# A change to a kernel

A Trainium2 kernel in raw Bass. Each change is traced through the code before it is run; then its result is given, and at the end why.

## The inputs

The reference program's inputs, by name, type and shape:

~~~text
L0_attn_x: float32 [2, 2048, 128]
L0_attn_wq: float32 [128, 1024]
L0_attn_wk_down: float32 [128, 64]
L0_attn_wv_down: float32 [128, 64]
L0_attn_wk_up: float32 [32, 128]
L0_attn_wv_up: float32 [32, 128]
L0_attn_wo: float32 [1024, 128]
L0_ffn_w1_w: float32 [512, 128]
L0_ffn_w1_s: float32 [512]
L0_ffn_w2_w: float32 [512, 128]
L0_ffn_w2_s: float32 [512]
L0_ffn_h1_w: float32 [512, 512]
L0_ffn_h1_s: float32 [512]
L0_ffn_h2_w: float32 [512, 512]
L0_ffn_h2_s: float32 [512]
L0_ffn_w3_w: float32 [128, 512]
L0_ffn_w3_s: float32 [128]
~~~

## The kernel

This version passes the check below. Parts that the changes do not touch are left out, as marked.

~~~python
import numpy as np
import concourse.bass as bass
from concourse import mybir
from contextlib import ExitStack
F32 = mybir.dt.float32
F32R = mybir.dt.float32r
BF16 = mybir.dt.bfloat16
F16 = mybir.dt.float16
ALU = mybir.AluOpType
ACT = mybir.ActivationFunctionType
AX = mybir.AxisListType
ds = bass.ds
P = 128
BATCH, SEQ, DM = 2, 2048, 128
TOK = BATCH * SEQ
HEADS, KV, HD, LAT = 8, 2, 128, 32
REP = HEADS // KV
HID = 512
FFN_W, FFN_COLS = {}, 0
for _name, _in, _out in (("w1", DM, HID), ("w2", DM, HID), ("h1", HID, HID), ("h2", HID, HID), ("w3", HID, DM)):
    FFN_W[_name] = (FFN_COLS, _in // 128, _out)
    FFN_COLS += _in // 128 * _out
EPS = 1e-5
GT = 512
TPG = GT // P
GROUPS = TOK // GT
QG = SEQ // GT
KT = SEQ // P
VW = LAT + 1
VPARTS = 3
# ... lines 31 to 36 left out
class Chain:
    def __init__(self, eng, sem, base=0):
        self.eng, self.sem, self.base, self.n = eng, sem, base, 0
    def __call__(self, ins):
# ... lines 41 to 47 stand in the diff
    with ExitStack() as keep:
        sb = lambda name, shape, dt: keep.enter_context(nc.sbuf_tensor(name, shape, dt))
        W = {}
        W["ident"] = sb("ident", [P, P], F32)
        W["identb"] = sb("identb", [P, P], BF16)
# ... lines 53 to 68 stand in the diff
        sem = lambda name: ctx.enter_context(nc.semaphore(name))
        psum = lambda name, shape: ctx.enter_context(nc.psum_tensor(name, shape, F32))
# ... lines 71 to 73 left out
        wvu_pad = sb("wvu_pad", [P, REP, REP, LAT], F32)
# ... lines 75 to 81 stand in the diff
        rstd = [sb(f"rstd{u}", [P, TPG], F32) for u in range(2)]
        xn = [sb(f"xn{u}", [P, TPG, DM], F32) for u in range(2)]
# ... lines 84 to 91 left out
        held = sb("held", [P, 1], F32)
# ... lines 93 to 96 left out
        psA = psum("psA", [P, KV, P])
        psW = psum("psW", [P, KV, P])
# ... lines 99 to 105 stand in the diff
        t_ready = sem("t_ready")
# ... lines 107 to 110 left out
        hi_ready = sem("hi_ready")
        lo_ready = sem("lo_ready")
        v_ready = sem("v_ready")
        vf_ready = sem("vf_ready")
        stored = [sem(f"stored{u}") for u in range(2)]
# ... lines 116 to 127 stand in the diff
                sp.dma_start(wvd_sb[:, :], wvd).then_inc(w_loaded, 16)
                sp.dma_start(wo_sb[:, :, :], wo.rearrange("(h d) m -> d h m", d=HD)).then_inc(w_loaded, 16)
# ... lines 130 to 139 stand in the diff
                    for u in range(2):
                        tok = ds(sp.snap((2 * i + u) * GT), GT)
                        tiles = ds(sp.snap((2 * i + u) * TPG), TPG)
                        sp.wait_ge(lo_ready, 3 * (2 * i + u + 2))
                        for c in range(KV):
                            sp.dma_start(q_dram[1, c * P:(c + 1) * P, tok], ql[u][:, c, :].bitcast(F32))\
                              .then_inc(stored[u], 16)
                            sp.dma_start(q_dram[0, c * P:(c + 1) * P, tok], qh[u][:, c, :].bitcast(F32))\
                              .then_inc(stored[u], 16)
                        sp.dma_start(k_dram[0, :, tok], kh[u][:, :].bitcast(F32)).then_inc(stored[u], 16)
                        sp.dma_start(k_dram[1, :, tok], kl[u][:, :].bitcast(F32)).then_inc(stored[u], 16)
                        sp.wait_ge(v_ready, 2 * i + u + 1)
# ... lines 152 to 164 stand in the diff
                pool.affine_select(out=W["ident"][:, :], in_=W["ident"][:, :], compare_op=ALU.not_equal, fill=1.0,
                                   base=0, pattern=[[-1, P]], channel_multiplier=1).then_inc(p1, 1)
                pool.wait_ge(p1, 2)
                pool.tensor_copy(W["identb"][:, :], W["ident"][:, :]).then_inc(consts, 1)
                def rstd_of(j, u):
                    pool.wait_ge(mv_ready, j + 1)
                    pool.tensor_tensor(ve[u][:, :], mv[u][:, :, 1], W["eps"][:, :], ALU.add).then_inc(p1, 1)
                    pool.wait_ge(p1, 2 + j + 1)
                    pool.tensor_tensor(rstd[u][:, :], ve[u][:, :], W["mhalf"][:, :], ALU.pow).then_inc(rstd_ready, 1)
                rstd_of(0, 0)
                with pool.Fori(0, GROUPS // 2) as i:
                    for u in range(2):
# ... lines 177 to 180 left out
                        part = [vp[u][:, :, :, VW * n:VW * n + LAT] for n in range(VPARTS)]
# ... lines 182 to 188 left out
            def _(act):
# ... lines 190 to 193 left out
                act.activation(W["wo_eff"][:, :, :], psW[:, :, :], ACT.Copy).then_inc(w_ready, 1)
                with act.Fori(0, GROUPS // 2) as i:
                    for u in range(2):
# ... lines 197 to 204 stand in the diff
                        for c in range(KV):
                            act.wait_ge(proj_ready, 4 * j + 2 + c)
                            act.activation(qh[u][:, c, :], psQ[c][:, :], ACT.Copy).then_inc(hi_ready, 1)
# ... lines 208 to 211 left out
            def _(dve):
# ... lines 213 to 217 left out
                dve.wait_ge(d1, 4)
# ... lines 219 to 228 stand in the diff
                    for t in range(TPG):
                        last = dve.bn_aggr(mv[u][:, t, :], bst[u][:, t, :])
                    last.then_inc(mv_ready, 1)
                def normalise(j, u):
# ... lines 233 to 241 stand in the diff
                    for u in range(2):
# ... lines 243 to 253 left out
            def _(pe):
# ... lines 255 to 288 left out
NP_BUF = 5
# ... lines 290 to 296 stand in the diff
        self.tiles, at = [], 0
        for kt in (first, first + 1):
# ... lines 299 to 302 left out
        self.first = first == 0
        self.last = first + 2 == TPG * (self.g + 1)
PAIRS = [Pair(job, first) for job in range(JOBS) for first in range(0, TPG * (job % QG + 1), 2)]
STEPS = len(PAIRS)
# ... lines 307 to 321 left out
def rest_columns(k):
    width = PAIRS[k % STEPS].width
    cut = int(width * POOL_SHARE) // 64 * 64
    return slice(0, cut), slice(cut, width)
def ended(p):
# ... lines 327 to 333 stand in the diff
        psum = lambda name, shape: ctx.enter_context(nc.psum_tensor(name, shape, F32))
        qs = [sb(f"qs{e}", [P, SEQ], F32R) for e in range(BATCH)]
        ks = [sb(f"ks{e}", [P, SEQ], F32R) for e in range(BATCH)]
# ... lines 337 to 354 left out
        v_loaded = [sem(f"v_loaded{e}") for e in range(BATCH)]
# ... lines 356 to 362 stand in the diff
        nmax_ready = sem("nmax_ready")
# ... lines 364 to 393 left out
        with nc.Block() as block:
            @block.sync
            def _(sp):
                def load_qk(h, e):
# ... lines 398 to 401 left out
                    for n, part in enumerate((0, 1, 0)):
                        sp.dma_start(ks[e][n * LAT:(n + 1) * LAT, :].bitcast(F32),
                                     k_dram[part, ds(h // REP * LAT, LAT), tok]).then_inc(qk_loaded[e], 16)
# ... lines 405 to 415 stand in the diff
                        sp.wait_ge(pv_done, FREE_P + h * STEPS + STEPS // BATCH * (e + 1))
                        load_v(h + 1, e)
            @block.gpsimd
            def _(pool):
# ... lines 420 to 429 left out
                def body(h, last):
                    for p in range(STEPS):
                        k = pair_at(p + LAG, last)
                        if k is not None:
                            take_rest(pool, k, h * STEPS + k, rest_columns(k)[0], rest_pool)
# ... lines 435 to 441 stand in the diff
            @block.scalar
            def _(act):
                act.sem_inc(exp_done, FREE_ST)
# ... lines 445 to 456 left out
                def body(h, last):
                    for p in range(STEPS + 1):
                        if p < STEPS and (k := pair_at(p + LAG, last)) is not None:
                            exponentials(k, h * STEPS + k)
                        for job, number in turns(p, h, last):
                            mrow(job, number)
                        if (job := ended(p)) is not None:
                            act.wait_ge(pv_done, FREE_P + h * STEPS + p + 1)
# ... lines 465 to 471 stand in the diff
                    mrow(job, job)
# ... lines 473 to 476 left out
            def _(dve):
# ... lines 478 to 517 left out
                def body(h, last):
                    for p in range(STEPS + 1):
                        for n in share(p, last):
                            maximum(n, h)
                        if p < STEPS:
                            k = pair_at(p + LAG - 1, last)
                            if k is not None:
# ... lines 525 to 530 stand in the diff
                    take_rest(dve, k, k, rest_columns(k)[1], rest_dve)
                heads(body)(dve)
            @block.tensor
            def _(pe):
                pe.sem_inc(pv_done, FREE_P)
                def scores_q(n, h):
# ... lines 537 to 542 left out
                    bank = s_max[n % 2]
# ... lines 544 to 597 left out
                def body(h, last):
                    turned = len(PRE_TURNS) + h * JOBS
                    for p in range(STEPS + 1):
                        chunks = share(p, last)
                        if chunks:
                            scores_q(chunks[0], h)
                        if p < STEPS and (k := pair_at(p + LAG, last)) is not None:
                            scores_k(k, h * STEPS + k, h)
                        for n in chunks[1:]:
                            scores_q(n, h)
                        if (job := ended(p - 1)) is not None:
                            turn_sums(job, h * JOBS + job, turned)
                        for _, number in turns(p, h, last):
                            turn_maxima(number, h * JOBS + ended_before(p))
                            turned = turned + 1
                        if p < STEPS:
                            multiply(p, h)
# ... lines 615 to 619 left out
                        turn_maxima(CHUNKS[n - TURN][0], 0)
# ... lines 621 to 634 stand in the diff
        mv = {n: sb(f"f_mv_{n}", [P, TPG, 2], F32) for n in "abo"}
# ... lines 636 to 658 stand in the diff
        rs = {n: sem(f"rstd_{n}") for n in "abo"}
        pc = {n: sem(f"pool_{n}") for n in "abo"}
# ... lines 661 to 672 stand in the diff
                    body(i, 2 * i + u, u)
# ... lines 674 to 735 stand in the diff
                            act.wait_ge(prod_done, MT * j + m - 1)
                        act.activation(sg[m % 2][:, :], ring[2 * m % 4][:, :], ACT.Silu, scale=W["s1"][:, m:m + 1])\
                           .then_inc(silu_done, 1)
# ... lines 739 to 833 stand in the diff
                                             start=(c == 0), stop=(c == KV - 1))
                    last.then_inc(ao_ready, 1)
                def n_turn(j):
                    pe.wait_ge(xn_ready, j + 1)
# ... lines 838 to 892 stand in the diff
    import concourse.bacc as bacc
# ... lines 894 to 905 stand in the diff
    aps = {n: nc.dram_tensor("in_" + n, a.shape, F32, kind="ExternalInput").ap() for n, a in ins.items()}
# ... lines 907 to 910 left out
~~~

## The check

Each version is built for the chip and then run in the instruction-level simulator with its race detector on. The run must end, and the outputs must be finite and agree with the reference within bounds. A version can fail by a data race, a semaphore race, a deadlock, NaN or inf, wrong values, a read of memory that it has not written, or a refusal by the build. The simulator fills memory that was never written with NaN and refuses most reads of bytes that still belong to an earlier tile. The race detector takes semaphore waits and drains, with what follows from them, as order. Queue order serves between TensorE's matmuls and transposes, except in the row-tile case below; on another engine it does not order a compute instruction's write after an earlier compute instruction's read, whatever the distance. It also counts as data races, when nothing orders them, two engines on one PSUM bank and 32-partition quadrant, reads included; two matmuls from different row tiles of one tiling mode into one bank and quadrant; and two Pool instructions in which different Q7 cores both read or both write the same 16 partitions, the cores being counted from each operand's start partition. A wait on an engine's compute instruction covers its earlier compute instructions. Most reads of SBUF or PSUM bytes last written under another tensor's name are refused, padding included.

## Change 1, to the kernel above

~~~diff
--- before.py
+++ after.py
@@ -41,7 +41,7 @@
         self.n += 1
         ins.then_inc(self.sem, 1)
         self.eng.wait_ge(self.sem, self.base + self.n)
-def layer(nc, x, wqT, wkd, wvd, wkuT, wvuT, wo, w1T, w2T, h1T, h2T, w3T, s1, s2, sh1, sh2, s3, out):
+def layer(nc, x, wqT, wkd, wvd, wkuT, wvuT, wo, ffn_w, s1, s2, sh1, sh2, s3, out):
     q_dram = nc.dram_tensor("q_parts", [2, HEADS * LAT, TOK], F32, kind="Internal").ap()
     k_dram = nc.dram_tensor("k_parts", [2, KV * LAT, TOK], F32, kind="Internal").ap()
     v_dram = nc.dram_tensor("v_parts", [P, KV, TOK // P, VC], BF16, kind="Internal").ap()
@@ -53,16 +53,20 @@
         W["mhalf"] = sb("mhalf", [P, TPG], F32)
         W["eps"] = sb("eps", [P, TPG], F32)
         W["wo_eff"] = sb("wo_eff", [P, KV, DM], F32)
-        for n, dt in (("raw", F32), ("hi", F32R), ("lo", F32R)):
-            W["w_" + n] = sb("ffn_w_" + n, [P, FFN_COLS], dt)
+        W["w_hi"] = sb("ffn_w_hi", [P, FFN_COLS], F32R)
+        W["w_lo"] = sb("ffn_w_lo", [P, FFN_COLS], F32R)
+        W["w_raw"] = sb("ffn_w_raw", [P, FFN_COLS // HEADS], F32)
+        W["w_cut"] = sb("ffn_w_cut", [P, FFN_COLS // HEADS], F32)
+        W["ones"] = sb("ones", [P, 1], F32)
+        W["x"] = sb("x_all", [P, TOK // P, DM], F32)
         W["s1"], W["s2"], W["sh1"], W["sh2"] = (sb("scale_" + n, [P, 4], F32) for n in ("w1", "w2", "h1", "h2"))
         W["s3"] = sb("scale_w3", [P, 1], F32)
         W["y"] = sb("y_lat", [P, BATCH * KT, HEADS * LAT], F32)
-        prepare(nc, W, x, wqT, wkd, wvd, wkuT, wvuT, wo, w1T, w2T, h1T, h2T, w3T, s1, s2, sh1, sh2, s3,
+        prepare(nc, W, x, wqT, wkd, wvd, wkuT, wvuT, wo, ffn_w, s1, s2, sh1, sh2, s3,
                 q_dram, k_dram, v_dram)
-        attend(nc, W, q_dram, k_dram, v_dram)
-        finish(nc, W, x, out)
-def prepare(nc, W, x, wqT, wkd, wvd, wkuT, wvuT, wo, w1T, w2T, h1T, h2T, w3T, s1, s2, sh1, sh2, s3,
+        attend(nc, W, ffn_w, q_dram, k_dram, v_dram)
+        finish(nc, W, out)
+def prepare(nc, W, x, wqT, wkd, wvd, wkuT, wvuT, wo, ffn_w, s1, s2, sh1, sh2, s3,
             q_dram, k_dram, v_dram):
     with ExitStack() as ctx:
         sb = lambda name, shape, dt: ctx.enter_context(nc.sbuf_tensor(name, shape, dt))
@@ -75,7 +79,6 @@
         wkd_sb = sb("wkd_sb", [P, KV * LAT], F32)
         wvd_sb = sb("wvd_sb", [P, KV * LAT], F32)
         q_w = sb("q_w", [P, KV, P], F32)
-        xs = [sb(f"xs{u}", [P, TPG, DM], F32) for u in range(2)]
         bst = [sb(f"bst{u}", [P, TPG, 6], F32) for u in range(2)]
         mv = [sb(f"mv{u}", [P, TPG, 2], F32) for u in range(2)]
         ve = [sb(f"ve{u}", [P, TPG], F32) for u in range(2)]
@@ -99,7 +102,7 @@
         w_loaded = sem("w_loaded")
         ffn_loaded = sem("ffn_loaded")
         consts = sem("consts")
-        x_loaded = [sem(f"x_loaded{u}") for u in range(2)]
+        x_loaded = sem("x_loaded")
         mv_ready = sem("mv_ready")
         rstd_ready = sem("rstd_ready")
         xn_ready = sem("xn_ready")
@@ -116,12 +119,16 @@
         d1 = sem("dve_chain")
         p1 = sem("pool_chain")
         v_chain = sem("v_chain")
+        X_LOADS = 4
+        XT = TOK // P // X_LOADS
+        def load_x(sp, n):
+            tiles = slice(n * XT, (n + 1) * XT)
+            sp.dma_start(W["x"][:, tiles, :], x[n * XT * P:(n + 1) * XT * P, :].rearrange("(t p) d -> p t d", p=P))\
+              .then_inc(x_loaded, 16)
         with nc.Block() as block:
             @block.sync
             def _(sp):
-                for j in range(2):
-                    sp.dma_start(xs[j][:, :, :], x[j * GT:(j + 1) * GT, :].rearrange("(t p) d -> p t d", p=P))\
-                      .then_inc(x_loaded[j], 16)
+                load_x(sp, 0)
                 sp.dma_start(wq_sb[:, :, :], wqT.rearrange("(h d) m -> d h m", d=HD)).then_inc(w_loaded, 16)
                 sp.dma_start(wku[:, :], wkuT).then_inc(w_loaded, 16)
                 sp.dma_start(wkd_sb[:, :], wkd).then_inc(w_loaded, 16)
@@ -130,10 +137,8 @@
                 sp.wait_ge(consts, 1)
                 for r in range(REP):
                     sp.dma_start(wvu_pad[:, r, r, :], wvuT).then_inc(w_loaded, 16)
-                for n, w in zip(FFN_W, (w1T, w2T, h1T, h2T, w3T)):
-                    at, k, m = FFN_W[n]
-                    sp.dma_start(W["w_raw"][:, at:at + k * m].rearrange("p (k m) -> p k m", k=k),
-                                 w.rearrange("(k p) m -> p k m", p=P)).then_inc(ffn_loaded, 16)
+                for n in range(1, X_LOADS):
+                    load_x(sp, n)
                 for n, s in (("s1", s1), ("s2", s2), ("sh1", sh1), ("sh2", sh2), ("s3", s3)):
                     sp.dma_start(W[n][:, :], s).then_inc(ffn_loaded, 16)
                 with sp.Fori(0, GROUPS // 2) as i:
@@ -152,13 +157,14 @@
                         sp.dma_start(v_dram[:, :, tiles, :], vp[u][:, :, :, :]).then_inc(stored[u], 16)
                 for u in range(2):
                     sp.wait_ge(stored[u], STORES * 16 * (GROUPS // 2 + 1))
-                    sp.wait_ge(x_loaded[u], 16 * (GROUPS // 2 + 1))
-                sp.wait_ge(ffn_loaded, 16 * 10)
+                sp.wait_ge(ffn_loaded, 16 * 5)
             @block.gpsimd
             def _(pool):
                 pool.memset(wvu_pad[:, :, :, :], 0.0).then_inc(consts, 1)
                 pool.memset(W["mhalf"][:, :], -0.5)
                 pool.memset(W["eps"][:, :], EPS)
+                pool.memset(W["ones"][:, :], 1.0)
+                pool.memset(W["w_cut"][:, :], 0.0)
                 pool.memset(zeros[:, :, :, :], 0.0)
                 pool.memset(W["ident"][:, :], 0.0).then_inc(p1, 1)
                 pool.wait_ge(p1, 1)
@@ -197,8 +203,6 @@
                         j = 2 * i + u
                         act.wait_ge(t_ready, j + 1)
                         act.activation(xnT[u][:, :], psT[:, :], ACT.Copy).then_inc(xnT_ready, 1)
-                        act.dma_start(xs[u][:, :, :], x[ds((j + 2) % GROUPS * GT, GT), :]
-                                      .rearrange("(t p) d -> p t d", p=P)).then_inc(x_loaded[u], 16)
                         act.wait_ge(stored[u], STORES * 16 * (i + 1))
                         act.wait_ge(proj_ready, 4 * j + 1)
                         act.activation(kh[u][:, :], psK[0:KV * LAT, :], ACT.Copy).then_inc(hi_ready, 1)
@@ -219,10 +223,11 @@
                 for u in range(2):
                     dve.sem_inc(stored[u], STORES * 16)
                 dve.sem_inc(lo_ready, 3)
+                def x_tile(j, t):
+                    return W["x"][:, ds(j % GROUPS * TPG + t, 1), :].rearrange("p o d -> p (o d)")
                 def moments(j, i, u):
-                    dve.wait_ge(x_loaded[u], 16 * (i + 1))
-                    for t in range(TPG):
-                        last = dve.bn_stats(bst[u][:, t, :], xs[u][:, t, :])
+                    for t in range(TPG):
+                        last = dve.bn_stats(bst[u][:, t, :], x_tile(j, t))
                     last.then_inc(d1, 1)
                     dve.wait_ge(d1, 4 + j + 1)
                     dve.memset(held[:, :], 0.0)
@@ -233,9 +238,10 @@
                     dve.wait_ge(mv_ready, j + 1)
                     dve.wait_ge(rstd_ready, j + 1)
                     for t in range(TPG):
-                        last = dve.tensor_scalar(xn[u][:, t, :], xs[u][:, t, :], mv[u][:, t, 0:1],
+                        last = dve.tensor_scalar(xn[u][:, t, :], x_tile(j, t), mv[u][:, t, 0:1],
                                                  rstd[u][:, t:t + 1], ALU.subtract, ALU.mult)
                     last.then_inc(xn_ready, 1)
+                dve.wait_ge(x_loaded, 16 * X_LOADS)
                 moments(0, 0, 0)
                 normalise(0, 0)
                 with dve.Fori(0, GROUPS // 2) as i:
@@ -290,7 +296,7 @@
 JOBS = BATCH * QG
 LEAD = 28
 TURN = 2
-POOL_SHARE = 0.75
+POOL_SHARE = 0.88
 class Pair:
     def __init__(self, job, first):
         self.job, self.e, self.g = job, job // QG, job % QG
@@ -327,7 +333,7 @@
     return PAIRS[p].job if 0 <= p < STEPS and PAIRS[p].last else None
 def ended_before(p):
     return sum(1 for m in range(p) if ended(m) is not None)
-def attend(nc, W, q_dram, k_dram, v_dram):
+def attend(nc, W, ffn_w, q_dram, k_dram, v_dram):
     with ExitStack() as ctx:
         sb = lambda name, shape, dt: ctx.enter_context(nc.sbuf_tensor(name, shape, dt))
         sem = lambda name: ctx.enter_context(nc.semaphore("a_" + name))
@@ -356,7 +362,8 @@
         consts = sem("consts")
         pool_chain = sem("pool_chain")
         dve_start = sem("dve_start")
-        w_hi_ready, w_lo_ready = sem("w_hi_ready"), sem("w_lo_ready")
+        w_loaded = sem("w_loaded")
+        w_hi_ready, w_lo_ready, cut_noted = sem("w_hi_ready"), sem("w_lo_ready"), sem("cut_noted")
         smax_ready = sem("smax_ready")
         max_done = sem("max_done")
         nmax_chain = sem("nmax_chain")
@@ -405,11 +412,17 @@
                 def load_v(h, e):
                     sp.dma_start(vs[e][:, :, :], v_dram[:, ds(h // REP, 1), e * KT:(e + 1) * KT, :]
                                  .rearrange("p o t c -> p (o t) c")).then_inc(v_loaded[e], 16)
+                def load_w(h):
+                    sp.dma_start(W["w_raw"][:, :], ffn_w[:, ds(h * (FFN_COLS // HEADS), FFN_COLS // HEADS)])\
+                      .then_inc(w_loaded, 16)
                 for e in range(BATCH):
                     load_qk(0, e)
                 for e in range(BATCH):
                     load_v(0, e)
+                load_w(0)
                 with sp.Fori(0, HEADS - 1) as h:
+                    sp.wait_ge(w_lo_ready, h + 1)
+                    load_w(h + 1)
                     for e in range(BATCH):
                         sp.wait_ge(st_ready, h * STEPS + STEPS // BATCH * (e + 1))
                         load_qk(h + 1, e)
@@ -435,7 +448,7 @@
                         if p == 2:
                             pool.wait_ge(w_hi_ready, h + 1)
                             part = ds(h * (FFN_COLS // HEADS), FFN_COLS // HEADS)
-                            pool.tensor_tensor(W["w_lo"][:, part], W["w_raw"][:, part],
+                            pool.tensor_tensor(W["w_lo"][:, part], W["w_raw"][:, :],
                                                W["w_hi"][:, part].bitcast(F32), ALU.subtract)\
                                 .then_inc(w_lo_ready, 1)
                 heads(body)(pool)
@@ -465,7 +478,8 @@
                             act.activation(acc_sb[job % 2][:, :], acc[0:VC, :], ACT.Copy).then_inc(acc_copied, 1)
                         if p == 0:
                             part = ds(h * (FFN_COLS // HEADS), FFN_COLS // HEADS)
-                            act.activation(W["w_hi"][:, part], W["w_raw"][:, part], ACT.Copy)\
+                            act.wait_ge(w_loaded, 16 * (h + 1))
+                            act.activation(W["w_hi"][:, part], W["w_raw"][:, :], ACT.Copy)\
                                .then_inc(w_hi_ready, 1)
                 act.wait_ge(consts, 2)
                 for job in PRE_TURNS:
@@ -525,6 +539,12 @@
                                 take_rest(dve, k, h * STEPS + k, rest_columns(k)[1], rest_dve)
                         if (job := ended(p - 1)) is not None:
                             weigh(job, h)
+                        if p == STEPS // 2:
+                            dve.wait_ge(w_lo_ready, h + 1)
+                            part = ds(h * (FFN_COLS // HEADS), FFN_COLS // HEADS)
+                            dve.scalar_tensor_tensor(out=W["w_cut"][:, :], in0=W["w_lo"][:, part].bitcast(F32),
+                                                     scalar=0.0, in1=W["w_cut"][:, :], op0=ALU.not_equal,
+                                                     op1=ALU.max).then_inc(cut_noted, 1)
                 for n in range(LEAD):
                     maximum(n, 0)
                 for k in range(LAG - 1):
@@ -621,14 +641,13 @@
                 for k in range(LAG):
                     scores_k(k, k, 0)
                 heads(body)(pe)
-def finish(nc, W, x, out):
+def finish(nc, W, out):
     with ExitStack() as ctx:
         sb = lambda name, shape, dt: ctx.enter_context(nc.sbuf_tensor(name, shape, dt))
         sem = lambda name: ctx.enter_context(nc.semaphore("f_" + name))
         psum = lambda name, shape: ctx.enter_context(nc.psum_tensor(name, shape, F32))
         MT = HID // P
         two = range(2)
-        xs = [sb(f"f_xs{u}", [P, TPG, DM], F32) for u in two]
         ys = [sb(f"f_ys{u}", [P, TPG, HEADS * LAT], F32) for u in two]
         yT = sb("f_yT", [P, KV, GT], F32)
         stats = {n: sb(f"f_stats_{n}", [P, TPG, 6], F32) for n in "abo"}
@@ -636,23 +655,27 @@
         ve = {n: sb(f"f_ve_{n}", [P, TPG], F32) for n in "abo"}
         rstd = {n: sb(f"f_rstd_{n}", [P, TPG], F32) for n in "abo"}
         nrm = sb("f_nrm", [P, TPG, DM], F32)
-        x1 = [sb(f"f_x1{u}", [P, TPG, DM], F32) for u in two]
         xn = sb("f_xn", [P, TPG, DM], F32)
-        xh = [sb(f"f_xh{u}", [P, GT], F32R) for u in two]
-        xl = [sb(f"f_xl{u}", [P, GT], F32R) for u in two]
+        xh = sb("f_xh", [P, GT], F32R)
+        xl = sb("f_xl", [P, GT], F32R)
         sg = [sb(f"f_sg{n}", [P, GT], F32) for n in two]
-        full = [sb(f"f_full{n}", [P, GT], F32) for n in two]
+        full = sb("f_full", [P, MT, GT], F32)
         hi = [sb(f"f_hi{n}", [P, MT, GT], F32R) for n in two]
         lo = [sb(f"f_lo{n}", [P, MT, GT], F32R) for n in two]
         oT = sb("f_oT", [P, GT], F32)
+        on = sb("f_on", [P, TPG, DM], F32)
+        res = [sb(f"f_res{u}", [P, TPG, DM], F32) for u in two]
         held = sb("f_held", [P, 1], F32)
-        on = [sb(f"f_on{u}", [P, TPG, DM], F32) for u in two]
-        res = [sb(f"f_res{u}", [P, TPG, DM], F32) for u in two]
+        held_p = sb("f_held_p", [P, 1], F32)
+        cut = sb("f_cut", [P, 1], F32)
+        cut_count = sb("f_cut_count", [1, 1], mybir.dt.int32)
         ring = [psum(f"f_ring{n}", [P, GT]) for n in range(4)]
-        psY = [psum(f"f_psY{c}", [P, TPG, P]) for c in range(KV)]
+        psY = psum("f_psY", [P, TPG, P])
+        psO = psum("f_psO", [P, TPG, P])
         psX = psum("f_psX", [P, TPG, DM])
         psN = psum("f_psN", [P, GT])
-        loaded = [sem(f"loaded{u}") for u in two]
+        y_banks = (psY, psO)
+        y_loaded = [sem(f"y_loaded{u}") for u in two]
         y_turned, yT_ready, ao_ready = sem("y_turned"), sem("yT_ready"), sem("ao_ready")
         st = {n: sem(f"stats_{n}") for n in "abo"}
         mv_ready = {n: sem(f"mv_ready_{n}") for n in "abo"}
@@ -661,12 +684,20 @@
         nrm_ready, x1_ready, xn_ready = sem("nrm_ready"), sem("x1_ready"), sem("xn_ready")
         n_turned, xh_ready, xl_ready = sem("n_turned"), sem("xh_ready"), sem("xl_ready")
         in_ready, silu_done, prod_done = sem("in_ready"), sem("silu_done"), sem("prod_done")
-        hid_ready, gelu_done, hi_ready, lo_ready = sem("hid_ready"), sem("gelu_done"), sem("hi_ready"), sem("lo_ready")
+        hid_ready, gelu_done, hi_ready = sem("hid_ready"), sem("gelu_done"), sem("hi_ready")
+        lo_dve, lo_pool = sem("lo_dve"), sem("lo_pool")
         o_ready, oT_ready, o_turned, on_ready = sem("o_ready"), sem("oT_ready"), sem("o_turned"), sem("on_ready")
         res_ready = sem("res_ready")
         stored = [sem(f"stored{u}") for u in two]
-        LAYERS = 3
-        PARTS = LAYERS * MT
+        cut_found, cut_counted, cut_known = sem("cut_found"), sem("cut_counted"), sem("cut_known")
+        HIGHS, LOWS_DVE, LOWS_POOL = 3 * MT, MT // 2 + 2 * MT, MT // 2
+        def wait_low(eng, j, layer, m):
+            if layer == 0 and m % 2 == 0:
+                eng.wait_ge(lo_pool, LOWS_POOL * j + m // 2 + 1)
+            elif layer == 0:
+                eng.wait_ge(lo_dve, 1 + LOWS_DVE * j + (m + 1) // 2)
+            else:
+                eng.wait_ge(lo_dve, 1 + LOWS_DVE * j + MT // 2 + (layer - 1) * MT + m + 1)
         def groups(eng, body):
             with eng.Fori(0, GROUPS // 2) as i:
                 for u in two:
@@ -674,62 +705,84 @@
         with nc.Block() as block:
             @block.sync
             def _(sp):
-                def load(j, u):
-                    sp.dma_start(xs[u][:, :, :], x[ds(j * GT, GT), :].rearrange("(t p) d -> p t d", p=P))\
-                      .then_inc(loaded[u], 16)
-                    sp.dma_start(ys[u][:, :, :], W["y"][:, ds(j * TPG, TPG), :]).then_inc(loaded[u], 16)
-                load(0, 0)
+                def load_y(j, u):
+                    sp.dma_start(ys[u][:, :, :], W["y"][:, ds(j % GROUPS * TPG, TPG), :]).then_inc(y_loaded[u], 16)
+                for j in range(4):
+                    if j >= 2:
+                        sp.wait_ge(y_turned, KV * (j - 1))
+                    load_y(j, j % 2)
                 def body(i, j, u):
-                    sp.wait_ge(x1_ready, j + 1)
-                    load((j + 1) % GROUPS, 1 - u)
-                    sp.wait_ge(res_ready, j + 1)
-                    sp.dma_start(out[ds(j * GT, GT), :].rearrange("(t p) d -> p t d", p=P), res[u][:, :, :])\
-                      .then_inc(stored[u], 16)
+                    sp.wait_ge(y_turned, KV * (j + 3))
+                    load_y(j + 4, u)
+                    sp.wait_ge(res_ready, 1 + j + 1)
+                    sp.dma_start(out[ds(j * GT, GT), :].rearrange("(t p) d -> p t d", p=P), res[1 - u][:, :, :])\
+                      .then_inc(stored[1 - u], 16)
                 groups(sp, body)
                 for u in two:
-                    sp.wait_ge(stored[u], 16 * (GROUPS // 2 + 1))
+                    sp.wait_ge(y_loaded[u], 16 * (2 + GROUPS // 2))
+                sp.wait_ge(stored[0], 16 * (2 + GROUPS // 2))
+                sp.wait_ge(stored[1], 16 * (1 + GROUPS // 2))
             @block.gpsimd
             def _(pool):
-                for u in two:
-                    pool.sem_inc(stored[u], 16)
-                def rstd_of(n, j):
-                    pool.wait_ge(mv_ready[n], j + 1)
+                pool.sem_inc(stored[0], 32)
+                pool.sem_inc(stored[1], 16)
+                def rstd_of(n, count):
+                    pool.wait_ge(mv_ready[n], count)
                     pool.tensor_tensor(ve[n][:, :], mv[n][:, :, 1], W["eps"][:, :], ALU.add).then_inc(pc[n], 1)
-                    pool.wait_ge(pc[n], j + 1)
+                    pool.wait_ge(pc[n], count)
                     pool.tensor_tensor(rstd[n][:, :], ve[n][:, :], W["mhalf"][:, :], ALU.pow).then_inc(rs[n], 1)
-                def front(j, i, u):
-                    rstd_of("a", j)
+                def x_group(j):
+                    return W["x"][:, ds(j % GROUPS * TPG, TPG), :]
+                def add_attention(j):
                     pool.wait_ge(nrm_ready, j + 1)
-                    pool.tensor_tensor(x1[u][:, :, :], xs[u][:, :, :], nrm[:, :, :], ALU.add).then_inc(x1_ready, 1)
-                    rstd_of("b", j)
-                pool.wait_ge(loaded[0], 32)
-                front(0, 0, 0)
+                    pool.memset(held_p[:, :], 0.0)
+                    pool.tensor_tensor(x_group(j), x_group(j), nrm[:, :, :], ALU.add).then_inc(x1_ready, 1)
+                def add_ffn(j, i, u):
+                    pool.wait_ge(on_ready, j + 1)
+                    pool.wait_ge(stored[u], 16 * (i + 1))
+                    pool.memset(held_p[:, :], 0.0)
+                    pool.tensor_tensor(res[u][:, :, :], x_group(j + GROUPS - 1), on[:, :, :], ALU.add)\
+                        .then_inc(res_ready, 1)
+                def low(j, m):
+                    pool.wait_ge(hi_ready, HIGHS * j + m + 1)
+                    pool.tensor_tensor(lo[0][:, m, :], full[:, m, :], hi[0][:, m, :].bitcast(F32), ALU.subtract)\
+                        .then_inc(lo_pool, 1)
+                rstd_of("a", 1)
+                add_attention(0)
+                rstd_of("b", 1)
                 def body(i, j, u):
-                    pool.wait_ge(loaded[1 - u], 32 * (i + u + 1))
-                    front(j + 1, i + u, 1 - u)
-                    rstd_of("o", j)
-                    pool.wait_ge(on_ready, 1 + j + 1)
-                    pool.wait_ge(stored[u], 16 * (i + 1))
-                    pool.tensor_tensor(res[u][:, :, :], x1[u][:, :, :], on[u][:, :, :], ALU.add)\
-                        .then_inc(res_ready, 1)
+                    low(j, 0)
+                    low(j, 2)
+                    rstd_of("a", 1 + j + 1)
+                    add_attention(j + 1)
+                    rstd_of("o", j + 1)
+                    rstd_of("b", 1 + j + 1)
+                    add_ffn(j, i, u)
                 groups(pool, body)
+                rstd_of("o", GROUPS + 1)
+                add_ffn(GROUPS, GROUPS // 2, 0)
             @block.scalar
             def _(act):
-                act.sem_inc(oT_ready, 1)
                 def y_out(j):
                     for c in range(KV):
                         act.wait_ge(y_turned, KV * j + c + 1)
-                        act.activation(yT[:, c, :], psY[c][:, :, :].rearrange("p t q -> p (t q)"), ACT.Copy)\
+                        act.activation(yT[:, c, :], y_banks[c][:, :, :].rearrange("p t q -> p (t q)"), ACT.Copy)\
                            .then_inc(yT_ready, 1)
-                def n_out(j, u):
+                def n_out(j):
                     act.wait_ge(n_turned, j + 1)
-                    act.activation(xh[u][:, :], psN[:, :], ACT.Copy).then_inc(xh_ready, 1)
+                    act.activation(xh[:, :], psN[:, :], ACT.Copy).then_inc(xh_ready, 1)
+                def o_out(j):
+                    act.wait_ge(o_ready, j + 1)
+                    act.wait_ge(o_turned, j + 1)
+                    act.activation(oT[:, :], psN[:, :], ACT.Copy, scale=W["s3"][:, 0:1]).then_inc(oT_ready, 1)
                 y_out(0)
-                n_out(0, 0)
+                y_out(1)
+                n_out(0)
                 def body(i, j, u):
                     def high(m):
                         act.wait_ge(prod_done, MT * j + m + 1)
-                        act.activation(hi[0][:, m, :], full[m % 2][:, :], ACT.Copy).then_inc(hi_ready, 1)
+                        act.activation(hi[0][:, m, :], full[:, m, :], ACT.Copy).then_inc(hi_ready, 1)
+                    o_out(j)
                     for m in range(MT):
                         act.wait_ge(in_ready, 2 * (MT * j + m) + 1)
                         if m >= 2:
@@ -739,95 +792,114 @@
                         if m >= 1:
                             high(m - 1)
                     high(MT - 1)
-                    y_out(j + 1)
                     for layer, scale in ((1, "sh1"), (2, "sh2")):
                         for m in range(MT):
                             act.wait_ge(hid_ready, 2 * MT * j + (layer - 1) * MT + m + 1)
                             s = W[scale][:, m:m + 1]
                             act.activation(hi[layer % 2][:, m, :], ring[m][:, :], ACT.Gelu, scale=s)\
                                .then_inc(hi_ready, 1)
-                            act.wait_ge(lo_ready, PARTS * j + layer * MT + m - 1)
-                            act.activation(full[m % 2][:, :], ring[m][:, :], ACT.Gelu, scale=s)\
-                               .then_inc(gelu_done, 1)
-                    act.wait_ge(o_ready, j + 1)
-                    act.activation(oT[:, :], ring[0][:, :], ACT.Copy, scale=W["s3"][:, 0:1]).then_inc(oT_ready, 1)
-                    n_out(j + 1, 1 - u)
+                            wait_low(act, j, layer - 1, m)
+                            act.activation(full[:, m, :], ring[m][:, :], ACT.Gelu, scale=s).then_inc(gelu_done, 1)
+                            if layer == 2 and m == 1:
+                                n_out(j + 1)
+                    y_out(j + 2)
                 groups(act, body)
+                o_out(GROUPS)
             @block.vector
             def _(dve):
-                dve.sem_inc(on_ready, 1)
-                def moments(n, j, src):
-                    for t in range(TPG):
-                        last = dve.bn_stats(stats[n][:, t, :], src[:, t, :])
+                dve.sem_inc(lo_dve, 1)
+                dve.reduce_max(cut[:, :], W["w_cut"][:, :], AX.X).then_inc(cut_found, 1)
+                dve.wait_ge(cut_counted, 1)
+                dve.tensor_copy(cut_count[0:1, 0:1], psO[0:1, 0, 0:1]).then_inc(cut_known, 1)
+                def moments(n, count, src):
+                    for t in range(TPG):
+                        last = dve.bn_stats(stats[n][:, t, :], src(t))
                     last.then_inc(st[n], 1)
-                    dve.wait_ge(st[n], j + 1)
+                    dve.wait_ge(st[n], count)
                     dve.memset(held[:, :], 0.0)
                     for t in range(TPG):
                         last = dve.bn_aggr(mv[n][:, t, :], stats[n][:, t, :])
                     last.then_inc(mv_ready[n], 1)
-                def normalise(n, j, dst, src, done):
-                    dve.wait_ge(mv_ready[n], j + 1)
-                    dve.wait_ge(rs[n], j + 1)
-                    for t in range(TPG):
-                        last = dve.tensor_scalar(dst[:, t, :], src[:, t, :], mv[n][:, t, 0:1],
+                def normalise(n, count, dst, src, done):
+                    dve.wait_ge(mv_ready[n], count)
+                    dve.wait_ge(rs[n], count)
+                    for t in range(TPG):
+                        last = dve.tensor_scalar(dst[:, t, :], src(t), mv[n][:, t, 0:1],
                                                  rstd[n][:, t:t + 1], ALU.subtract, ALU.mult)
                     last.then_inc(done, 1)
-                def front(j, u):
-                    def first():
-                        dve.wait_ge(ao_ready, j + 1)
-                        moments("a", j, psX)
-                    def second():
-                        normalise("a", j, nrm, psX, nrm_ready)
-                    def third():
-                        dve.wait_ge(x1_ready, j + 1)
-                        moments("b", j, x1[u])
-                    def fourth():
-                        normalise("b", j, xn, x1[u], xn_ready)
-                    return first, second, third, fourth
-                def n_low(j, u):
+                def attention_moments(j):
+                    dve.wait_ge(ao_ready, j + 1)
+                    moments("a", j + 1, lambda t: psX[:, t, :])
+                def attention_normalise(j):
+                    normalise("a", j + 1, nrm, lambda t: psX[:, t, :], nrm_ready)
+                def x1_tile(j):
+                    return lambda t: W["x"][:, ds(j % GROUPS * TPG + t, 1), :].rearrange("p o d -> p (o d)")
+                def x1_moments(j):
+                    dve.wait_ge(x1_ready, j + 1)
+                    dve.memset(held[:, :], 0.0)
+                    moments("b", j + 1, x1_tile(j))
+                def x1_normalise(j):
+                    normalise("b", j + 1, xn, x1_tile(j), xn_ready)
+                def output_moments(j):
+                    dve.wait_ge(o_turned, 1 + j + 1)
+                    moments("o", j + 1, lambda t: psO[:, t, :])
+                def output_normalise(j):
+                    normalise("o", j + 1, on, lambda t: psO[:, t, :], on_ready)
+                def n_low(j):
                     dve.wait_ge(xh_ready, j + 1)
-                    dve.tensor_tensor(xl[u][:, :], psN[:, :], xh[u][:, :].bitcast(F32), ALU.subtract)\
-                       .then_inc(xl_ready, 1)
-                for step in front(0, 0):
-                    step()
-                n_low(0, 0)
+                    dve.tensor_tensor(xl[:, :], psN[:, :], xh[:, :].bitcast(F32), ALU.subtract).then_inc(xl_ready, 1)
+                attention_moments(0)
+                attention_normalise(0)
+                x1_moments(0)
+                x1_normalise(0)
+                n_low(0)
                 def body(i, j, u):
                     def low(layer, m):
-                        dve.wait_ge(hi_ready, PARTS * j + layer * MT + m + 1)
+                        dve.wait_ge(hi_ready, HIGHS * j + layer * MT + m + 1)
                         if layer:
                             dve.wait_ge(gelu_done, 2 * MT * j + (layer - 1) * MT + m + 1)
-                        dve.tensor_tensor(lo[layer % 2][:, m, :], full[m % 2][:, :],
-                                          hi[layer % 2][:, m, :].bitcast(F32), ALU.subtract).then_inc(lo_ready, 1)
+                        dve.tensor_tensor(lo[layer % 2][:, m, :], full[:, m, :], hi[layer % 2][:, m, :].bitcast(F32),
+                                          ALU.subtract).then_inc(lo_dve, 1)
+                    dve.wait_ge(lo_dve, 1 + LOWS_DVE * j)
                     for m in range(MT):
                         dve.wait_ge(in_ready, 2 * (MT * j + m) + 2)
-                        if m >= 2:
-                            dve.wait_ge(lo_ready, PARTS * j + m - 1)
                         dve.wait_ge(silu_done, MT * j + m + 1)
-                        dve.scalar_tensor_tensor(out=full[m % 2][:, :], in0=ring[2 * m % 4 + 1][:, :],
+                        dve.scalar_tensor_tensor(out=full[:, m, :], in0=ring[2 * m % 4 + 1][:, :],
                                                  scalar=W["s2"][:, m:m + 1], in1=sg[m % 2][:, :],
                                                  op0=ALU.mult, op1=ALU.mult).then_inc(prod_done, 1)
-                        if m >= 1:
-                            low(0, m - 1)
-                    low(0, MT - 1)
-                    for m in range(MT):
-                        low(1, m)
-                    for m, step in zip(range(MT), front(j + 1, 1 - u)):
-                        step()
-                        low(2, m)
-                    n_low(j + 1, 1 - u)
-                    dve.wait_ge(o_turned, j + 1)
-                    moments("o", j, psY[0])
-                    normalise("o", j, on[u], psY[0], on_ready)
+                        if m == 2:
+                            low(0, 1)
+                    low(0, 3)
+                    attention_moments(j + 1)
+                    low(1, 0)
+                    attention_normalise(j + 1)
+                    low(1, 1)
+                    output_moments(j)
+                    low(1, 2)
+                    x1_moments(j + 1)
+                    low(1, 3)
+                    output_normalise(j)
+                    low(2, 0)
+                    x1_normalise(j + 1)
+                    low(2, 1)
+                    n_low(j + 1)
+                    low(2, 2)
+                    low(2, 3)
                 groups(dve, body)
+                output_moments(GROUPS)
+                output_normalise(GROUPS)
             @block.tensor
             def _(pe):
-                def y_turn(u):
-                    for c in range(KV):
-                        for t in range(TPG):
-                            last = pe.transpose(psY[c][:, t, :], ys[u][:, t, c * P:(c + 1) * P], W["ident"][:, :])
-                        last.then_inc(y_turned, 1)
+                pe.sem_inc(o_ready, 1)
+                pe.sem_inc(o_turned, 1)
+                def y_turn(i, u, c):
+                    pe.wait_ge(y_loaded[u], 16 * (i + 1))
+                    for t in range(TPG):
+                        last = pe.transpose(y_banks[c][:, t, :], ys[u][:, t, c * P:(c + 1) * P], W["ident"][:, :])
+                    last.then_inc(y_turned, 1)
                 def project(j):
                     pe.wait_ge(yT_ready, KV * (j + 1))
+                    pe.wait_ge(nrm_ready, j)
                     for t in range(TPG):
                         for c in range(KV):
                             last = pe.matmul(psX[:, t, :], yT[:, c, t * P:(t + 1) * P], W["wo_eff"][:, c, :],
@@ -838,55 +910,78 @@
                     for t in range(TPG):
                         last = pe.transpose(psN[:, t * P:(t + 1) * P], xn[:, t, :], W["ident"][:, :])
                     last.then_inc(n_turned, 1)
-                def product(bank, w, k, m, high, low, first, last):
-                    at, _, outs = FFN_W[w]
-                    at += k * outs + m * P
-                    wh, wl = W["w_hi"][:, at:at + P], W["w_lo"][:, at:at + P]
-                    pe.matmul(bank, wh, high, start=first, stop=False)
-                    pe.matmul(bank, wl, high, start=False, stop=False)
-                    return pe.matmul(bank, wh, low, start=False, stop=last)
-                pe.wait_ge(loaded[0], 32)
-                y_turn(0)
+                def o_turn(j):
+                    pe.wait_ge(oT_ready, j + 1)
+                    for t in range(TPG):
+                        last = pe.transpose(psO[:, t, :], oT[:, t * P:(t + 1) * P], W["ident"][:, :])
+                    last.then_inc(o_turned, 1)
+                def feed_forward(low_weights):
+                    def product(bank, w, k, m, high, low, first, last):
+                        at, _, outs = FFN_W[w]
+                        at += k * outs + m * P
+                        wh, wl = W["w_hi"][:, at:at + P], W["w_lo"][:, at:at + P]
+                        pe.matmul(bank, wh, high, start=first, stop=False)
+                        if low_weights:
+                            pe.matmul(bank, wl, high, start=False, stop=False)
+                        return pe.matmul(bank, wh, low, start=False, stop=last)
+                    def hidden(w, layer, j, m, ks):
+                        for k in ks:
+                            if m == 0 or (m == 1 and k == MT - 1):
+                                pe.wait_ge(hi_ready, HIGHS * j + (layer - 1) * MT + k + 1)
+                                wait_low(pe, j, layer - 1, k)
+                            last = product(ring[m][:, :], w, k, m, hi[(layer - 1) % 2][:, k, :],
+                                           lo[(layer - 1) % 2][:, k, :], k == 0, k == MT - 1)
+                        if ks[-1] == MT - 1:
+                            last.then_inc(hid_ready, 1)
+                    def body(i, j, u):
+                        pe.wait_ge(xh_ready, j + 1)
+                        pe.wait_ge(xl_ready, j + 1)
+                        for m in range(MT):
+                            if m >= 2:
+                                pe.wait_ge(prod_done, MT * j + m - 1)
+                            for n, w in enumerate(("w1", "w2")):
+                                product(ring[2 * m % 4 + n][:, :], w, 0, m, xh[:, :], xl[:, :], True, True)\
+                                    .then_inc(in_ready, 1)
+                        project(j + 1)
+                        o_turn(j)
+                        for layer, w in ((1, "h1"), (2, "h2")):
+                            if layer == 1:
+                                pe.wait_ge(prod_done, MT * j + MT - 1)
+                            hidden(w, layer, j, 0, range(MT - 1))
+                            hidden(w, layer, j, 1, range(MT - 1))
+                            hidden(w, layer, j, 0, [MT - 1])
+                            hidden(w, layer, j, 1, [MT - 1])
+                            if layer == 2:
+                                n_turn(j + 1)
+                            hidden(w, layer, j, 2, range(MT))
+                            hidden(w, layer, j, 3, range(MT))
+                        pe.wait_ge(on_ready, j + 1)
+                        pe.wait_ge(xl_ready, 1 + j + 1)
+                        for k in range(MT):
+                            if k == MT - 1:
+                                for c in range(KV):
+                                    y_turn(i + 1, u, c)
+                            pe.wait_ge(hi_ready, HIGHS * j + 2 * MT + k + 1)
+                            wait_low(pe, j, 2, k)
+                            last = product(psN[:, :], "w3", k, 0, hi[0][:, k, :], lo[0][:, k, :],
+                                           k == 0, k == MT - 1)
+                        last.then_inc(o_ready, 1)
+                    groups(pe, body)
+                pe.wait_ge(cut_found, 1)
+                pe.matmul(psO[0:1, 0, 0:1], cut[:, :], W["ones"][:, :], start=True, stop=True).then_inc(cut_counted, 1)
+                pe.wait_ge(cut_known, 1)
+                for c in range(KV):
+                    y_turn(0, 0, c)
                 project(0)
+                for c in range(KV):
+                    y_turn(0, 1, c)
                 n_turn(0)
-                def body(i, j, u):
-                    pe.wait_ge(xh_ready, j + 1)
-                    pe.wait_ge(xl_ready, j + 1)
-                    pe.wait_ge(oT_ready, j + 1)
-                    for m in range(MT):
-                        if m >= 2:
-                            pe.wait_ge(prod_done, MT * j + m - 1)
-                        for n, w in enumerate(("w1", "w2")):
-                            product(ring[2 * m % 4 + n][:, :], w, 0, m, xh[u][:, :], xl[u][:, :], True, True)\
-                                .then_inc(in_ready, 1)
-                    pe.wait_ge(loaded[1 - u], 32 * (i + u + 1))
-                    pe.wait_ge(on_ready, j + 1)
-                    y_turn(1 - u)
-                    for layer, w in ((1, "h1"), (2, "h2")):
-                        for m in range(MT):
-                            if layer == 1 and m in (0, 2):
-                                pe.wait_ge(prod_done, MT * j + 3 + m // 2)
-                            for k in range(MT):
-                                if m == 0:
-                                    pe.wait_ge(hi_ready, PARTS * j + (layer - 1) * MT + k + 1)
-                                    pe.wait_ge(lo_ready, PARTS * j + (layer - 1) * MT + k + 1)
-                                last = product(ring[m][:, :], w, k, m, hi[(layer - 1) % 2][:, k, :],
-                                               lo[(layer - 1) % 2][:, k, :], k == 0, k == MT - 1)
-                            last.then_inc(hid_ready, 1)
-                        if layer == 1:
-                            project(j + 1)
-                    for k in range(MT):
-                        pe.wait_ge(hi_ready, PARTS * j + 2 * MT + k + 1)
-                        pe.wait_ge(lo_ready, PARTS * j + 2 * MT + k + 1)
-                        last = product(ring[0][:, :], "w3", k, 0, hi[0][:, k, :], lo[0][:, k, :],
-                                       k == 0, k == MT - 1)
-                    last.then_inc(o_ready, 1)
-                    n_turn(j + 1)
-                    pe.wait_ge(oT_ready, 1 + j + 1)
-                    for t in range(TPG):
-                        last = pe.transpose(psY[0][:, t, :], oT[:, t * P:(t + 1) * P], W["ident"][:, :])
-                    last.then_inc(o_turned, 1)
-                groups(pe, body)
+                any_low = pe.value_load(cut_count[0:1, 0:1], min_val=0, max_val=P)
+                with pe.If(any_low == 0):
+                    feed_forward(False)
+                with pe.Else():
+                    feed_forward(True)
+                o_turn(GROUPS)
 def kernel(L0_attn_x, L0_attn_wq, L0_attn_wk_down, L0_attn_wv_down, L0_attn_wk_up, L0_attn_wv_up, L0_attn_wo,
            L0_ffn_w1_w, L0_ffn_w1_s, L0_ffn_w2_w, L0_ffn_w2_s, L0_ffn_h1_w, L0_ffn_h1_s, L0_ffn_h2_w, L0_ffn_h2_s,
            L0_ffn_w3_w, L0_ffn_w3_s):
@@ -894,12 +989,12 @@
     from concourse.bass_utils import run_bass_kernel_spmd
     f = lambda a: np.ascontiguousarray(np.asarray(a))
     column = lambda s: f(np.asarray(s).reshape(-1, P).T)
+    tiles = lambda w: np.asarray(w).T.reshape(-1, P, np.asarray(w).shape[0]).transpose(1, 0, 2).reshape(P, -1)
     ins = {
         "x": f(L0_attn_x).reshape(TOK, DM), "wqT": f(np.asarray(L0_attn_wq).T), "wkd": f(L0_attn_wk_down),
         "wvd": f(L0_attn_wv_down), "wkuT": f(np.asarray(L0_attn_wk_up).T), "wvuT": f(np.asarray(L0_attn_wv_up).T),
-        "wo": f(L0_attn_wo), "w1T": f(np.asarray(L0_ffn_w1_w).T), "w2T": f(np.asarray(L0_ffn_w2_w).T),
-        "h1T": f(np.asarray(L0_ffn_h1_w).T), "h2T": f(np.asarray(L0_ffn_h2_w).T),
-        "w3T": f(np.asarray(L0_ffn_w3_w).T), "s1": column(L0_ffn_w1_s), "s2": column(L0_ffn_w2_s),
+        "wo": f(L0_attn_wo), "ffn_w": np.concatenate([tiles(w) for w in (L0_ffn_w1_w, L0_ffn_w2_w, L0_ffn_h1_w,
+                                                                  L0_ffn_h2_w, L0_ffn_w3_w)], axis=1), "s1": column(L0_ffn_w1_s), "s2": column(L0_ffn_w2_s),
         "sh1": column(L0_ffn_h1_s), "sh2": column(L0_ffn_h2_s), "s3": column(L0_ffn_w3_s),
     }
     nc = bacc.Bacc("TRN2", target_bir_lowering=False, num_devices=1)
~~~

### Trace

Step 1. The diff in order.
- Signatures: five FFN weights become one `ffn_w`.
- Persistent buffers: `W["w_raw"]` shrinks to 704 columns; `W["w_cut"]`, `W["ones"]`, `W["x"]` are new.
- `prepare`: `xs` goes and four `load_x` DMAs on `x_loaded` come; `ffn_loaded` now ends at 80; Pool gains two memsets; DVE reads `x_tile`.
- `POOL_SHARE` goes from 0.75 to 0.88.
- `attend`: `load_w` per head on `w_loaded`; `w_raw` indexed whole; DVE notes nonzero low weights in `w_cut`.
- `finish`: x1 kept in `W["x"]`; single `xh`, `xl`, `on`; `full` has four parts; banks are `ring[0..3]`, `psY`, `psO`, `psX`, `psN`; the output path runs one group late; low parts are split over DVE and Pool; PE branches on `cut_count`.
- Host: `tiles` packs the weights.

Step 2. Space and layout. `W["x"]` takes 32*128*4 = 16384 bytes, and the raw weights fall from 22528 to 2816, with 2816 for `w_cut`. The persistent total shrinks slightly. In `finish`, `full` grows by 4 KiB while `xs`, `x1` and one each of `xh`, `xl` and `on` leave. There are eight PSUM banks before and after (4 + psY + psO + psX + psN). The host's `tiles(w)` gives [p, k, m] flattened, the same order as `FFN_W` with columns `at + k*outs + m`; 512+512+2048+2048+512 = 5632, and 5632/8 = 704. Shapes agree.

Step 3. `prepare` loads. Do several DMAs on one semaphore leave a gap? `dve.wait_ge(x_loaded, 16 * X_LOADS)` asks for all 64, so partial counts cannot satisfy it. It stands ahead of `moments(0, 0, 0)`. Five scale loads give 80 on `ffn_loaded`, matching `16 * 5`.

Step 4. `attend` weights. Head 0: `load_w(0)`; Act waits 16 and writes `w_hi`; Pool waits `w_hi_ready` 1, reads `w_raw`, increments `w_lo_ready`. `load_w(1)` waits `w_lo_ready` 1, so both readers are done. Last trip h=6 waits 7 and loads part 7, for which Act waits 128. DVE waits `w_lo_ready` h+1 before reading `w_lo`. `w_cut` is written at head h and read at head h+1 on DVE; many waits on engines that themselves wait on later DVE work lie between (Act and PE use DVE's maxima), though some of those lines are left out. Its first contents come from Pool's memset in the earlier block.

Step 5. `POOL_SHARE`: width 1024 gives 896 and 128; 384, if a pair is that narrow, gives 320 and 64. Neither part is empty. `take_rest` is left out.

Step 6. Branch value. DVE reduces `w_cut` and increments `cut_found`; PE multiplies [P,1] by [P,1] into `psO[0:1, 0, 0:1]`; DVE waits `cut_counted`, copies to int32; PE waits `cut_known` before `y_turn` and before `value_load`. `W["ones"]` was set in `prepare`. This chain is ordered.

Step 7. The `ys` ring. `load_y(2)` waits `y_turned` 2 and `load_y(3)` waits 4; PE's two prologue turns give 2 and 4. Body j turns group j+2 and then `load_y(j + 4, u)` waits 2(j+3). For j=0 that is 6, met after `y_turn(1, 0, c)`. At j=7 it is 20, matching ten turned groups. Is `yT` overwritten by `y_out(1)` while `project(0)` reads it? `y_out(1)` waits `y_turned` 3, incremented by a transpose after `project(0)` in PE order, so it is closed.

Step 8. Stores. `stored[0]` starts at 32. `add_ffn(2)` asks 32, `add_ffn(4)` asks 48, and `add_ffn(8)` asks 80, with stores at j=1,3,5 giving 80. The final waits are 96 and 80, both reached. Body j stores `res[1-u]` after `res_ready` j+2, which is `add_ffn(j+1)`, the output of group j.

Step 9. Low counts. DVE makes 2+4+4 = 10 per group (`LOWS_DVE` = 2+8), Pool 2. For layer 0, m=1 waits 1+10j+1 and m=3 waits 1+10j+2; m=0 and 2 wait 2j+1 and 2j+2. All match issue order, and `hi_ready` advances 12 per group.

Step 10. `psN` now has two uses: n-transposes read by Act (`n_out`) and DVE (`n_low`), and the w3 product read by Act (`o_out`). Are the two readers kept apart? A middle trip j=3: `n_out(4)` reads psN; DVE `n_low(4)` waits `xh_ready` 5, reads, increments `xl_ready` to 5. PE runs `pe.wait_ge(xl_ready, 1 + j + 1)` = 5 ahead of w3, then `o_ready` becomes 5. Act's `o_out(4)` waits `o_ready` 5. So DVE's read precedes Act's second read.

Step 11. The first trip is different. PE opens with `pe.sem_inc(o_ready, 1)` and `pe.sem_inc(o_turned, 1)`, ahead of everything. Act runs `y_out(0)`, `y_out(1)`, then `n_out(0)`: it waits `n_turned` 1, copies psN into `xh`, increments `xh_ready`. Its next instruction is `o_out(0)`: `act.wait_ge(o_ready, 1)` and `act.wait_ge(o_turned, 1)` are already met by the seeds, and `act.activation(oT[:, :], psN[:, :], ...)` reads psN over 128 partitions. DVE, released by `xh_ready` 1, runs `dve.tensor_tensor(xl[:, :], psN[:, :], xh...)` on the same bank.

Step 12. Does anything order that pair? DVE's read increments `xl_ready`, which only PE waits on, in its body. Act reaches `o_out(0)` with no wait on `xl_ready` nor on anything PE does after it; `in_ready` is waited only afterwards. In the other direction, DVE waits for `xh_ready` 1, from the instruction before `o_out(0)`. Thus both reads are released together, on one bank and all four quadrants. The Trainium skill's PSUM page says a ScalarE read with a VectorE read on one bank and quadrant collides, and the check counts reads.

Step 13. Would that junk read otherwise do harm? psN has been written, and junk group output goes to `res[0]`, which is never stored before `add_ffn(2)` replaces it. Values are unaffected in the simulator.

Step 14. Remaining banks. `psO`: `o_turn(0)` waits `oT_ready` 1, after Act's `y_out(1)` read; `y_turn` in the body waits `on_ready` j+1, after DVE's reads. `psX`: `project(j)` waits `nrm_ready` j. `n_turn(j+1)` follows `o_turn(j)`, whose wait covers `o_out(j)`. `W["x"]`: `add_ffn(8)` reads group 7, while `add_attention(8)` rewrites group 0, already used by `add_ffn(1)`. These hold.

Step 15. Weighing. No space, count or deadlock fault appeared. The seeded `o_out(0)` against `n_low(0)` on psN is unordered on every schedule and both start at the same release. The forecast is a data race in `finish`, at the first trip of Act's loop.

Verdict before the run: it fails with a data race (chance of passing: 6 in 100).

### Result

The version failed with a data race.

~~~text
PsumBankConflict: PSUM bank conflict (core 0): DVE READ(f_psN) and the earlier Activation READ(f_psN) both use PSUM bank 7, partitions 0-31, and nothing orders them: the earlier instruction is Activation instruction #504 and engine DVE is only synchronized with Activation instructions through #503.
Prior Instruction I-4515 : ACT Activation wait:S[f_o_turned]>=R[Activation_tmp_4511] out=[dt.float32@f_oT_set:[[512, 128], [1, 512]]] in=[dt.float32@f_psN_set:[[512, 128], [1, 512]], 0, dt.float32@scale_w3_set:[[1, 128], [1, 1]], 0] func=ActivationFunctionType.Copy  update:S[f_oT_ready]++1
Current Instruction I-4822 : DVE TensorTensor wait:S[f_xh_ready]>=1 out=[dt.float32r@f_xl_set:[[512, 128], [1, 512]]] in=[dt.float32@f_psN_set:[[512, 128], [1, 512]], dt.float32@f_xh_set:[[512, 128], [1, 512]]] op=AluOpType.subtract  update:S[f_xl_ready]++1
~~~

## Trying a fix

Steps 10 to 12 found this fault. Activation instruction #504, I-4515, is `o_out(0)`, passed by the seeds; DVE's I-4822 is `n_low(0)`, synchronized only through #503, `n_out(0)`. Both read `f_psN`, bank 7. `o_out` must wait for `n_low`'s `xl_ready`, which keeps the late output path.

~~~diff
--- before.py
+++ after.py
@@ -773,4 +773,5 @@
                     act.activation(xh[:, :], psN[:, :], ACT.Copy).then_inc(xh_ready, 1)
                 def o_out(j):
+                    act.wait_ge(xl_ready, j + 1)
                     act.wait_ge(o_ready, j + 1)
                     act.wait_ge(o_turned, j + 1)
~~~

`n_low(j)` raises `xl_ready` to j+1, so `o_out(j)` now follows DVE's read of psN on every trip. `n_low(0)` needs only `n_out(0)`, and the final `o_out(8)` needs 9, raised in trip 7, so no deadlock appears. The next increment follows `n_out(j+1)`, behind this wait in Act's order. Other bank reuses recount as ordered. Left-out lines and a second fault hidden in `finish` are the remaining risk. Chance of passing: 83 in 100.

The patched version failed with a data race.

~~~text
RaceCondition: Single-core race (core 0)
WRITE(f_held) without proper synchronization with prior op WRITE(f_held) which is DVE instruction #1559, but this WRITE is only synchronized with DVE instructions through #1558.
Prior Instruction I-4929 : DVE Memset wait:S[f_stats_o]>=R[DVE_tmp_4926] out=[dt.float32@f_held_set:[[1, 128], [1, 1]]] mode=Const constant=0 
Current Instruction I-4942 : DVE Memset wait:S[f_x1_ready]>=R[DVE_tmp_4886] out=[dt.float32@f_held_set:[[1, 128], [1, 1]]] mode=Const constant=0 
~~~

### A second try, on top of the first

The first fault is gone: the psN conflict no longer appears, and another one that it hid now shows. Both ends are DVE memsets of `f_held`. DVE instruction #1559, I-4929, stands behind `f_stats_o`, so it is the memset inside `output_moments(j)`. I-4942 waits on `f_x1_ready`: it is the memset that the change added to `x1_moments(j + 1)`, synchronized only through #1558. Between them `low(1, 2)` waits for no DVE instruction after #1559. `x1_ready` does not cover it either, since Pool runs `add_attention(j + 1)` before `rstd_of("o", j + 1)`. The memsets in `moments` follow a wait on their own `bn_stats`, which covers every earlier memset; only the added one lacks this. It needs a wait or an explicit drain that covers the memset before it, or its own bytes. A separate buffer adds no wait, and `st["b"]` orders its next write. Pool's `held_p` writes have `pc` waits between them.

~~~diff
--- before.py
+++ after.py
@@ -668,4 +668,5 @@
         held = sb("f_held", [P, 1], F32)
         held_p = sb("f_held_p", [P, 1], F32)
+        held_x = sb("f_held_x", [P, 1], F32)
         cut = sb("f_cut", [P, 1], F32)
         cut_count = sb("f_cut_count", [1, 1], mybir.dt.int32)
@@ -838,5 +839,5 @@
                 def x1_moments(j):
                     dve.wait_ge(x1_ready, j + 1)
-                    dve.memset(held[:, :], 0.0)
+                    dve.memset(held_x[:, :], 0.0)
                     moments("b", j + 1, x1_tile(j))
                 def x1_normalise(j):
~~~

`held_x` is written only in `x1_moments`, and the `st["b"]` wait right after it orders each write before the next trip's. Every remaining write of `held` follows an `st` wait behind the previous one. No count or wait changes, so no deadlock can come from it, and the space is one [P, 1] buffer in a block that otherwise gave up several KiB. A third ordering fault later in the trip could still be hidden. Chance of passing: 80 in 100.

The patched version passed the check.

The passed run confirms both mends together, not on a chip; `held_x` was not tested without the `xl_ready` wait. That wait cures the `psN` conflict and gives up only the overlap of `o_out(0)` with `n_low(0)`; later trips had the order through PE. `held_x` removes a real unordered write but changes no result: both memsets write 0.0 and no printed line reads `held`. It costs one [P, 1] buffer. No other printed place needs the mend.

## Why change 1 failed

The first rule comes from the check: two engines on one PSUM bank and quadrant need an order, reads included. In the passing kernel the output path read `ring[0]`, after a real `o_ready`, so `psN` had no second Act reader.

The second fault has its own rule: two writes by DVE to the same bytes need a semaphore wait or a drain between them, whatever their values. Before the change only `moments` wrote `held`, always behind its own `bn_stats` wait.

A chip would be harmed if the two reads of `psN` overlap (not run). The Trainium skill's PSUM page reports ScalarE-read with VectorE-read collisions: status 1004, and mostly wrong data. `xl` feeds the real matmuls of group 0. The unordered writes of `held` would leave zero there in either order.

The trace in hindsight. The forecast before the first run was right, and steps 11 and 12 decided it. The recount bears out `y_turned` 20 at j=7, `stored[0]` 96 and `stored[1]` 80 at the end, 10 DVE lows per group, and PE's wait for `xl_ready` 5 before `o_ready` 5 at j=3.

The trace followed banks, counts and data buffers but not the scratch tile `held`. Step 1 does not list the memset added to `x1_moments`, and step 15's weighing leaves it out, so the second fault showed only once the first was gone.

Step 13 speaks only for the simulator; on a chip the real `xl` could be damaged. Step 4's order for `w_cut` between heads and step 5's widths rest partly on left-out lines; the passed check raised no fault there.

To carry over. When a software pipeline is shifted by one group and its first trip is let through by seeded semaphores, trace that trip for every PSUM bank given a second reader: order that holds in later trips through another engine's real work may be missing there, and two reads of one bank and quadrant by ScalarE and VectorE collide if they overlap, so they need an order too. Trace scratch tiles as well: a write added to a shared one needs a wait or a drain that covers the write before it, even on the same engine (TensorE's matmuls and transposes apart, as the check says), or bytes of its own.
